# A change to a kernel

A Trainium2 kernel in raw Bass. Each change is traced through the code before it is run; then its result is given, and at the end why.

## The inputs

The reference program's inputs, by name, type and shape:

~~~text
x: float32 [4, 512, 128]
ctx_1024: float32 [4, 32, 128]
mask_BxSxS2_bf1: bool [4, 512, 32]
mask_BxS2_bf1: bool [4, 32]
mask_BxS2_ff1: float32 [4, 32]
L0_xattn_qkv_w: float32 [384, 128]
L0_xattn_qkv_b: float32 [384]
L0_xattn_sa_out_w: float32 [128, 128]
L0_xattn_sa_out_b: float32 [128]
L0_xattn_in_proj_w: float32 [384, 128]
L0_xattn_in_proj_b: float32 [384]
L0_xattn_mha_out_w: float32 [128, 128]
L0_xattn_mha_out_b: float32 [128]
L0_xattn_lin1_w: float32 [512, 128]
L0_xattn_lin1_b: float32 [512]
L0_xattn_lin2_w: float32 [128, 512]
L0_xattn_lin2_b: float32 [128]
L0_xattn_ln1_g: float32 [128]
L0_xattn_ln1_b: float32 [128]
L0_xattn_ln2_g: float32 [128]
L0_xattn_ln2_b: float32 [128]
L0_xattn_ln3_g: float32 [128]
L0_xattn_ln3_b: float32 [128]
L0_ffn_w_switch: float32 [128, 8]
L0_ffn_b_switch: float32 [8]
L0_ffn_w1: float32 [8, 128, 512]
L0_ffn_b1: float32 [8, 512]
L0_ffn_w2: float32 [8, 512, 128]
L0_ffn_b2: float32 [8, 128]
L1_xattn_Wq: float32 [128, 128]
L1_xattn_Wkv: float32 [128, 256]
L1_xattn_Wo: float32 [128, 128]
L1_ffn_slot_query: float32 [1, 16, 128]
L1_ffn_d_Wq: float32 [128, 128]
L1_ffn_d_Wk: float32 [128, 128]
L1_ffn_d_Wv: float32 [128, 128]
L1_ffn_d_Wo: float32 [128, 128]
L1_ffn_d_bq: float32 [128]
L1_ffn_d_bk: float32 [128]
L1_ffn_d_bv: float32 [128]
L1_ffn_d_bo: float32 [128]
L1_ffn_c_Wq: float32 [128, 128]
L1_ffn_c_Wk: float32 [128, 128]
L1_ffn_c_Wv: float32 [128, 128]
L1_ffn_c_Wo: float32 [128, 128]
L1_ffn_c_bq: float32 [128]
L1_ffn_c_bk: float32 [128]
L1_ffn_c_bv: float32 [128]
L1_ffn_c_bo: float32 [128]
L1_ffn_e_ln_g: float32 [16, 128]
L1_ffn_e_ln_b: float32 [16, 128]
L1_ffn_e_W1: float32 [16, 128, 512]
L1_ffn_e_b1: float32 [16, 512]
L1_ffn_e_Wg: float32 [16, 128, 512]
L1_ffn_e_bg: float32 [16, 512]
L1_ffn_e_W2: float32 [16, 512, 128]
L1_ffn_e_b2: float32 [16, 128]
L2_xattn_Wq: float32 [64, 128]
L2_xattn_Wk: float32 [64, 128]
L2_xattn_Wv: float32 [64, 128]
L2_xattn_Wout: float32 [128, 64]
L2_ffn_w_g: float32 [128, 8]
L2_ffn_c_fc: float32 [8, 128, 512]
L2_ffn_c_proj: float32 [8, 512, 128]
L3_xattn_wq: float32 [128, 128]
L3_xattn_bq: float32 [128]
L3_xattn_wk: float32 [128, 128]
L3_xattn_bk: float32 [128]
L3_xattn_wv: float32 [128, 128]
L3_xattn_bv: float32 [128]
L3_xattn_wo: float32 [128, 128]
L3_xattn_bo: float32 [128]
L3_ffn_router_w: float32 [8, 128]
L3_ffn_w1: float32 [8, 128, 256]
L3_ffn_b1: float32 [8, 256]
L3_ffn_w2: float32 [8, 256, 128]
L3_ffn_b2: float32 [8, 128]
~~~

## The kernel

This version passes the check below. Parts that the changes do not touch are left out, as marked.

~~~python
from contextlib import ExitStack
import numpy as np
import concourse.bass as bass
from concourse import mybir
ALU = mybir.AluOpType
ACT = mybir.ActivationFunctionType
AX = mybir.AxisListType
F32 = mybir.dt.float32
BF16 = mybir.dt.bfloat16
F32R = mybir.dt.float32r
U8 = mybir.dt.uint8
U32 = mybir.dt.uint32
P = 128
B = 4
S = 512
D = 128
NK = 32
C = S // P
E = 8
SE = 16
SLOTS = 16
EPS = 1e-5
# ... lines 23 to 25 left out
SKIP = 1e6
BIG = 1e30
ATT = {
# ... lines 29 to 42 left out
def attention(n):
    a = ATT[n]
    return ([("score", n, u) for u in range(a["nu"])] + [("maxima", n)] + [("prob", n, g) for g in range(a["G"])]
            + [("average", n), ("turn", "xn", a["PD"], None, None)])
# ... lines 47 to 64 left out
ACT_SHARE = 2
LAST_TURN = sum(q[0] == "turn" for q in SEQ0 + SEQ1 + SEQ2 + SEQ3) - 1
TURNS_TO_SLOTS = sum(q[0] == "turn" for q in SEQ0 + SEQ1)
def wavefront(make, seq):
    stages = [make[name](*how) if name in make else None for name, *how in seq]
    for step in range(len(stages) + B - 1):
        for t in reversed(range(B)):
            if 0 <= step - t < len(stages) and stages[step - t]:
                stages[step - t](t)
SQUARES = [("L0v", 128), ("L0so", 128), ("L0q", 128), ("L0k", 128), ("L0mv", 128), ("L0o", 128),
# ... lines 75 to 81 left out
COLUMNS = [("L0bv", 1), ("L0bq", 1), ("L0bk", 1), ("L0bl1", 4), ("L3bq", 1), ("L3bk", 1),
# ... lines 83 to 85 left out
ROWS = [("so_b", 128), ("g1", 128), ("b1", 128), ("mo_b", 128), ("g2", 128), ("b2", 128),
        ("l2_b", 128), ("g3", 128), ("b3", 128), ("L0mvb", 128), ("L3vb", 128), ("L3ob", 128),
        ("CBvb", 128), ("CBob", 128), ("Dob", 128), ("sw_b", 8)]
CONSTS = [("ident", 128), ("tri", 128), ("ones", 128), ("first", 8), ("base0", 8), ("base2", 8), ("tokid", 16), ("pos", 5), ("chunk", C)]
for _n, _a in ATT.items():
    CONSTS += [(_n + "_dim", _a["H"]), (_n + "_sel", _a["G"] * _a["H"])]
NEGS = [(_n, _a["R"]) for _n, _a in ATT.items()]
def places(fields):
    at, out = 0, {}
    for name, n in fields:
        out[name] = (at, at + n)
        at += n
    return out, at
SQ_AT, SQ_N = places(SQUARES)
COL_AT, COL_N = places(COLUMNS)
ROW_AT, ROW_N = places(ROWS)
CON_AT, CON_N = places(CONSTS)
NEG_AT, NEG_N = places(NEGS)
# ... lines 104 to 124 left out
def head_signs():
    out = np.zeros((16, NEG_N), np.float32)
    for n, a in ATT.items():
        of = np.arange(a["R"])[None, :] // a["nk"] == np.arange(a["H"])[:, None]
        out[:a["H"], slice(*NEG_AT[n])] = np.where(of, -1.0, 0.0)
    return out
def build(nc, ins, out):
    ctx = ExitStack()
    with ctx:
        def sb(name, shape, dt=F32):
            return ctx.enter_context(nc.sbuf_tensor(name, shape, dt))
        def under(name, shape):
            with nc.sbuf_tensor(name, shape, F32R) as t:
                return t
        def sem(name):
            return ctx.enter_context(nc.semaphore(name))
# ... lines 141 to 148 left out
        qTR = under("qTR", [P, B, S])
        qT = sb("qT", [P, B, S])
        bigR = under("bigR", [P, 4, B, S])
        big = sb("big", [P, 4, B, S])
# ... lines 153 to 169 left out
        RING = 5
        SLOT_BUFS = 10
# ... lines 172 to 176 left out
        KB, KR, VB = {}, {}, {}
# ... lines 178 to 263 left out
        yg = flat[:, 0:4096].rearrange("p (k c d) -> p k c d", k=2, c=B * C)
        ysb = qT[:, :, :].rearrange("p a b -> p (a b)")[:, 0:1280].rearrange("p (g n) -> p g n", g=2)
        tok_d = {"m0": nc.dram_tensor("tok0", (E * CAP0, D + 1), F32, kind="Internal").ap(),
                 "m2": nc.dram_tensor("tok2", (E * CAP2, D + 1), F32, kind="Internal").ap()}
        res_d = {"m0": nc.dram_tensor("res0", (B * S, D), F32, kind="Internal").ap(),
                 "m2": nc.dram_tensor("res2", (2 * B * S, D), F32, kind="Internal").ap()}
        ps = [ctx.enter_context(nc.psum_tensor(f"ps{i}", [P, 512], F32)) for i in range(8)]
# ... lines 271 to 285 left out
        def tile_sems(name):
            return [sem(f"{name}{t}") for t in range(B)]
# ... lines 288 to 293 left out
        qR_ready = sem("qR_ready")
        proj_mm, proj_ready = sem("proj_mm"), sem("proj_ready")
        out_mm = sem("out_mm")
        kv_rep, k_mm, k_sb, v_mm, v_sb, kv_ready = (sem(n) for n in ("kv_rep", "k_mm", "k_sb", "v_mm", "v_sb", "kv_ready"))
# ... lines 298 to 315 left out
        def W(name):
            return sq[:, slice(*SQ_AT[name])]
        def V(name, i=0, n=None):
            lo, hi = COL_AT[name]
            return col[:, lo + i:lo + i + (n or 1)]
        def ROW(name):
            return row[:, slice(*ROW_AT[name])]
        def K(name):
            return con[:, slice(*CON_AT[name])]
        ident = K("ident")
        def bc(ap, shape, axes):
            for i in axes:
                ap = ap.unsqueeze(i)
            return ap.to_broadcast(shape)
        units0 = {"m0": 0, "m2": 4 * E, "m3": 4 * E + 8 * E}
        cols = lambda c: slice(P * c, P * c + P)
        KV = {"L0": 0, "L1": 1, "L2": 2, "CB": 3, "L3": 4}
        keys_in = V("ctxT", 0, B * NK)
        block = ctx.enter_context(nc.Block())
        def slot_w(q):
            i = q % SLOT_BUFS
            return ring[:, i, :] if i < RING else moe_w[:, :, :].rearrange("p a b -> p (a b)")[:, 1536 * (i - RING):1536 * (i - RING + 1)]
        PLACED = {"m0": dict(cap=CAP0, eg=4, ranks=1), "m2": dict(cap=CAP2, eg=1, ranks=2)}
# ... lines 339 to 344 left out
        def probs_T(t, c):
            return big[:, 2:4, t, :].rearrange("p g (c n) -> p g c n", c=C)[:, :, c, :]
        def moe_load(sp, name, w, F, done):
            for e in range(E):
                sp.dma_start(w[:, e, 0:F], ins[name + "w1"][e]).then_inc(done, 16)
                sp.dma_start(w[:, e, F:2 * F].rearrange("p (c n) -> p c n", n=D),
                             ins[name + "w2"][e].rearrange("(c p) n -> p c n", p=P)).then_inc(done, 16)
        def stores(name, experts):
            before = 0 if name == "m0" else 16 * PLACED["m0"]["nb"] * E // 2
            return before + 16 * PLACED[name]["nb"] * experts
# ... lines 355 to 385 left out
            def slot_load(q):
                for j in range(3 * q, 3 * q + 3):
                    w = slot_w(q)[:, 512 * (j % 3):512 * (j % 3) + 512]
                    if j < 2 * SE:
                        sp.dma_start(w, ins[("ew1", "ewg")[j % 2]][j // 2]).then_inc(ld_e[q % SLOT_BUFS], 16)
                    else:
                        sp.dma_start(w.rearrange("p (c n) -> p c n", c=4),
                                     ins["ew2"][j - 2 * SE].rearrange("(c p) n -> p c n", p=P)).then_inc(ld_e[q % SLOT_BUFS], 16)
# ... lines 394 to 412 left out
            for q in range(RING, SLOT_BUFS):
                slot_load(q)
            sp.wait_ge(att_ready, B)
            for b in range(B):
                rows = slice(b * SLOTS, (b + 1) * SLOTS)
                sp.dma_start(eb1[rows, :], ins["eb1"]).then_inc(ld_eb, 16)
                sp.dma_start(ebg[rows, :], ins["ebg"]).then_inc(ld_eb, 16)
            for q in range(SLOT_BUFS, SE):
                sp.wait_ge(ey_use, q - SLOT_BUFS + 1)
                slot_load(q)
            sp.wait_ge(ey_use, SE)
            moe_load(sp, "m2", moe_w, 512, ld_m2)
            placed_traffic("m2", 1)
            moe_load(sp, "m3", w3, 256, ld_m3)
            for t in range(B):
                sp.wait_ge(y_used, E * B + t + 1)
                sp.dma_start(out[t].rearrange("(c p) d -> p c d", p=P), x[:, C * t:C * t + C, :]).then_inc(stored, 16)
            sp.wait_ge(stored, 16 * B)
        @block.tensor
        def _(pe):
            mm = nc.tensor.matmul
            n = dict(turn=0, proj=0, smax=0, att=0, blk=0, g=0, h=0, normed=0, after_average=0)
            source = {"xn": xn, "xs": xs}
            wq = {"L0v": W("L0v"), "L0q": W("L0q"), "L1q": W("L1q"), "Dk": W("Dk"), "CBq": W("CBq"), "L2q": W("L2q"), "L3q": W("L3q")}
            wout = {"L0so": W("L0so"), "L0o": W("L0o"), "L1o": W("L1o"), "CBo": W("CBo"), "L2o": wout2[:, :], "L3o": W("L3o")}
            wr = {k: W(k) for k in ("wr0", "wr2", "wr3")}
            def turn(src, width, affine, fold):
                k = n["turn"]
                n["turn"] += 1
                normed = None if n["after_average"] else n["normed"] - 1
                n["after_average"] = 0
                def stage(t):
                    pe.wait_ge(tok_ready, 4 * k + t + 1)
                    if normed is not None:
                        pe.wait_ge(tok_act, 4 * normed + t + 1)
                    for c in range(C):
                        last = nc.tensor.transpose(ps[2 * t][0:width, cols(c)], source[src][:, C * t + c, 0:width], ident)
                    last.then_inc(turned, 1)
                return stage
            def project(name):
                k = n["turn"] - 1
                n["proj"] += 1
                w = wq[name]
                width = w.shape[1]
                def stage(t):
                    pe.wait_ge(xT_ready, 4 * k + t + 1)
                    mm(ps[2 * t + 1][0:width, :], w, xT[:, t, :], start=True, stop=True).then_inc(proj_mm, 1)
                return stage
            def out_tokens(name):
                w = wout[name]
                width = w.shape[0]
                k = n["proj" if name == "L0so" else "turn"] - 1
                def stage(t):
                    if name == "L0so":
                        pe.wait_ge(proj_ready, 4 * k + t + 1)
                    else:
                        pe.wait_ge(xT_ready, 4 * k + t + 1)
                    src, bank = (qT, 0) if name == "L0so" else (xT, 1)
                    for c in range(C):
                        last = mm(ps[2 * t + bank][:, cols(c)], src[0:width, t, cols(c)], w, start=True, stop=True)
                    last.then_inc(out_mm, 1)
                return stage
            def up(f):
                k, blk = n["turn"] - 1, n["blk"]
                n["blk"] += 1
                def stage(t):
                    if f == 0:
                        pe.wait_ge(xT_ready, 4 * k + t + 1)
                        pe.wait_ge(ld_w2, 32)
                    if f >= 2:
                        pe.wait_ge(blk_sb[t], blk - 1)
                    mm(ps[2 * t + 1 - f % 2][:, :], W("L0l1")[:, cols(f)], xT[:, t, :], start=True, stop=True).then_inc(blk_mm[t], 1)
                return stage
            def down():
                blk = n["blk"]
                def stage(t):
                    pe.wait_ge(blk_sb[t], blk)
                    for c in range(C):
                        for f in range(4):
                            last = mm(ps[2 * t + 1][:, cols(c)], big[:, f, t, cols(c)], W("L0l2")[:, cols(f)], start=f == 0, stop=f == 3)
                    last.then_inc(out_mm, 1)
                return stage
            def score(name, u):
                a = ATT[name]
                R, H, cpu, PD = (a[i] for i in ("R", "H", "cpu", "PD"))
                proj, smax, n_att = n["proj"] - 1, n["smax"], n["att"]
                n["smax"] += 1
                def stage(t):
                    if u == 0:
                        pe.wait_ge(kv_ready, KV[name] + 1)
                        pe.wait_ge(kr_ready, KV[name] + 1)
                        pe.wait_ge(proj_ready, 4 * proj + t + 1)
                        pe.wait_ge(qR_ready, 4 * n_att + t + 1)
                        if name in ("L2", "L3"):
                            pe.wait_ge(masks, 1)
                    if u >= 2:
                        pe.wait_ge(s_max[t], smax - 1)
                    for i in range(cpu):
                        o = ps[2 * t + u % 2][:, i * R:(i + 1) * R]
                        if name == "L3":
                            mm(o, one_r[:, :], bc(m3r[0:1, t, :], [1, H, NK], [1]), start=True, stop=False)
                        if name == "L2":
                            mm(o, one_r[:, :], m2r[0:1, t, :], start=True, stop=False)
                        last = mm(o, qR[0:PD, t, cols(u * cpu + i)], KR[name][0:PD, t, 0:R], start=name not in ("L2", "L3"), stop=True)
                    last.then_inc(s_mm[t], 1)
                return stage
            def maxima(name):
                H, smax = ATT[name]["H"], n["smax"]
                def stage(t):
                    pe.wait_ge(s_max[t], smax)
                    for c in range(C):
                        last = nc.tensor.transpose(ps[2 * t][0:H, cols(c)], mx[:, C * t + c, 0:H], ident)
                    last.then_inc(m_turned, 1)
                n["att"] += 1
                return stage
            def prob(name, g):
                a = ATT[name]
                RB, H, PD = (a[i] for i in ("RB", "H", "PD"))
                att, blk = n["att"] - 1, n["blk"]
                n["blk"] += 1
                def stage(t):
                    if g == 0:
                        pe.wait_ge(mT_ready, 4 * att + t + 1)
                        pe.wait_ge(negs, 1)
                        if name == "L1":
                            pe.wait_ge(masks, 2)
                    if g >= 2:
                        pe.wait_ge(blk_sb[t], blk - 1)
                    o = ps[2 * t + 1 - g % 2][0:RB, :]
                    mm(o, KB[name][0:PD, t, g * RB:(g + 1) * RB], qT[0:PD, t, :], start=True, stop=False)
                    if name == "L1":
                        mm(o, rep2[:, :, :].rearrange("p a b -> p (a b)"), madd_k[:, t * S:(t + 1) * S], start=False, stop=False)
                    mm(o, neg[0:H, NEG_AT[name][0] + g * RB:NEG_AT[name][0] + (g + 1) * RB], mT[0:H, t, :], start=False, stop=True).then_inc(blk_mm[t], 1)
                return stage
            def average(name):
                a = ATT[name]
                RB, G = a["RB"], a["G"]
                wd = a["PD"] + a["H"]
                blk = n["blk"]
                n["after_average"] = 1
                def stage(t):
                    pe.wait_ge(blk_sb[t], blk)
                    for c in range(C):
                        o = ps[2 * t + c // 2][:, (c % 2) * wd:(c % 2 + 1) * wd]
                        for g in range(G):
                            last = mm(o, big[0:RB, g, t, cols(c)], VB[name][0:RB, t, g, 0:wd], start=g == 0, stop=g == G - 1)
                    last.then_inc(av_mm, 1)
                return stage
            def router(name):
                k = n["turn"] - 1
                def stage(t):
                    pe.wait_ge(xT_ready, 4 * k + t + 1)
                    for c in range(C):
                        last = mm(ps[2 * t + 1][:, c * E:(c + 1) * E], xT[:, t, cols(c)], wr[name], start=True, stop=True)
                    last.then_inc(lg_mm, 1)
                return stage
            def values():
                k = n["turn"] - 1
                def stage(t):
                    pe.wait_ge(xT_ready, 4 * k + t + 1)
                    for c in range(C):
                        last = mm(ps[2 * t][:, cols(c)], xT[:, t, cols(c)], W("Dv"), start=True, stop=True)
                    last.then_inc(dv_mm, 1)
                return stage
            def dscore(g):
                proj = n["proj"] - 1
                def stage(t):
                    if g == 0:
                        pe.wait_ge(proj_ready, 4 * proj + t + 1)
                    else:
                        pe.wait_ge(dv_sb, t + 1)
                    mm(ps[2 * t + 1 - g][:, :], qblk[:, 8 * g:8 * g + 8, :].rearrange("p h s -> p (h s)"), qT[:, t, :],
                       start=True, stop=True).then_inc(blk_mm[t], 1)
                n["blk"] += 1
                return stage
            def dturn(g):
                def stage(t):
                    pe.wait_ge(dnorm[t], g + 1)
                    for c in range(C):
                        last = nc.tensor.transpose(ps[2 * t + 1 - g][:, cols(c)], big[:, g, t, cols(c)], ident)
                    last.then_inc(dp_mm[t], 1)
                return stage
            def daverage():
                def stage(t):
                    pe.wait_ge(dp_sb[t], 2)
                    o = ps[2 * t][:, 0:2 * P]
                    for c in range(C):
                        last = mm(o, r[:, C * t + c, :], probs_T(t, c), start=c == 0, stop=c == C - 1)
                    last.then_inc(da_mm, 1)
                return stage
            def scale(where):
                n["normed"] += 1
            def count(name):
                k = 0 if name == "m0" else 1
                def stage(t):
                    pe.wait_ge(oh_ready, 4 * k + t + 1)
                    o = ps[2 * t][:, 0:C * E]
                    mm(o, tri[:, :], oh[:, C * t:C * t + C, :].rearrange("p a b -> p (a b)"), start=True, stop=False)
                    for c in range(C * t + C - 1):
                        later = min(C, C * t + C - 1 - c)
                        last = mm(o[:, (C - later) * E:], ones[:, :], bc(oh[:, c, :], [P, later, E], [1]),
                                  start=False, stop=c == C * t + C - 2)
                    last.then_inc(cum_mm, 1)
                return stage
            make = dict(turn=turn, project=project, out=out_tokens, up=up, down=down, score=score, maxima=maxima, prob=prob,
                        average=average, router=router, values=values, dscore=dscore, dturn=dturn, daverage=daverage, count=count, scale=scale)
            def prepare(name, keys):
                a = ATT[name]
                k = KV[name]
                pe.wait_ge(kv_rep, k + 1)
                mm(ps[0][0:a["PD"], 0:B * a["nk"]], W(name + "k"), keys, start=True, stop=True).then_inc(k_mm, 1)
                wv = W("L0mv") if name == "L0" else W(name + "v")
                for b in range(B):
                    last = mm(ps[1][0:a["RB"], b * a["PD"]:(b + 1) * a["PD"]], rep[:, b, 0:a["RB"]], wv,
                              start=True, stop=True)
                last.then_inc(v_mm, 1)
                pe.wait_ge(k_sb, k + 1)
                pe.wait_ge(v_sb, k + 1)
            def count_second():
                nb = B * C
                for c in range(nb):
                    mm(ps[2][:, 0:(nb + 1) * E], ones[:, :], bc(oh[:, c, :], [P, nb + 1, E], [1]), start=c == 0, stop=False)
                pe.wait_ge(oh_ready, 2 * B + 1)
                o = ps[2][:, E:(nb + 1) * E]
                mm(o, tri[:, :], oh[:, nb:2 * nb, :].rearrange("p a b -> p (a b)"), start=False, stop=False)
                for c in range(nb - 1):
                    last = mm(o[:, (c + 1) * E:], ones[:, :], bc(oh[:, nb + c, :], [P, nb - 1 - c, E], [1]),
                              start=False, stop=c == nb - 2)
                last.then_inc(cum_mm, 1)
            def product(o, high, low, x_high_, x_low_):
                mm(o, high, x_high_, start=True, stop=False)
                mm(o, high, x_low_, start=False, stop=False)
                mm(o, low, x_high_, start=False, stop=True).then_inc(h_mm, 1)
            def placed(name, k, loaded, bias, prepares):
                a = PLACED[name]
                nb, gb, eg, N = a["nb"], a["gb"], a["eg"], a["N"]
# ... lines 649 to 652 left out
                if name == "m0":
                    mm(ps[2][:, 0:SLOTS], W("Dq"), V("sqT", 0, SLOTS), start=True, stop=True).then_inc(dq_mm, 1)
                    pe.wait_ge(qblk_ready, 1)
                for att in prepares:
                    prepare(att, keys_in)
                g0, h0 = n["g"], n["h"]
                pe.wait_ge(loaded, 32 * E)
                if name == "m2":
                    pe.wait_ge(split, 8)
                def turn_group(g):
                    done = sum(1 for q in range(g + 1) if q % 2 == g % 2) + sum(1 for q in range(g0) if q % 2 == g % 2)
                    pe.wait_ge(g_ld[g % 2], 16 * done)
                    if g >= 1:
                        pe.wait_ge(gT_s, g0 + g)
                    for b in range(gb):
                        last = nc.tensor.transpose(ps[b // 4][:, cols(b % 4)], xg[:, g % 2, b * (D + 1):b * (D + 1) + D], ident)
                    last.then_inc(gT_m, 1)
                    n["g"] += 1
# ... lines 671 to 690 left out
                def results(e, units):
                    pe.wait_ge(h_act, units)
                    if e >= 2 or (e >= 1 and nb > 4):
                        pe.wait_ge(gy_sb, k * E + e - (1 if nb <= 4 else 0))
                    for b in range(nb):
                        o = ps[6 + (b // 4 if nb > 4 else e % 2)][:, cols(b % 4)]
                        for f in range(4):
                            last = mm(o, hid[:, e % 2, f, cols(b)], moe_w[:, e, 512 + P * f:512 + P * f + P],
                                      start=f == 0, stop=f == 3 and bias is None)
                        if bias is not None:
                            last = mm(o, ident[0:E, e:e + 1].to_broadcast([E, P]), bias[:, :], start=False, stop=True)
                    last.then_inc(gy_mm, 1)
                turn_group(0)
# ... lines 704 to 709 left out
            def mixture(w, F, loaded, bias):
                FC = F // P
                pe.wait_ge(oh_ready, 2 * B + 2)
                pe.wait_ge(split, 16)
                def hidden(i):
                    e, t = divmod(i, B)
                    if e == 0:
                        pe.wait_ge(x_low, t + 1)
                    for f in range(FC):
                        if i * FC + f >= 6:
                            pe.wait_ge(h_act, n["h"] - 5)
                        product(ps[(i * FC + f) % 6][:, :], w1_high["m3"][:, e, cols(f)], w1_low["m3"][:, e, cols(f)],
                                qTR[:, t, :], xnR[:, t, :])
                        n["h"] += 1
                    return n["h"]
                def outputs(i, units):
                    pe.wait_ge(h_act, units)
                    pe.wait_ge(y_used, B + i - 1)
                    e = i // B
                    for c in range(C):
                        for f in range(FC):
                            last = mm(ps[7 - i % 2][:, cols(c)], big[:, f, i % B, cols(c)],
                                      w[:, e, F + P * f:F + P * f + P], start=f == 0, stop=f == FC - 1)
                    last.then_inc(y_mm, 1)
                units = [hidden(i) for i in range(B)]
                pe.wait_ge(gate_ready, 1)
                nc.tensor.transpose(ps[6][:, 0:P], gate[:, :, :].rearrange("p a b -> p (a b)"), ident).then_inc(gT_mm, 1)
                pe.wait_ge(loaded, 32 * E)
                pe.wait_ge(gT_sb, 1)
                for t in range(B):
                    if t >= 2:
                        pe.wait_ge(y_used, t - 1)
                    mine = slice(C * E * t, C * E * (t + 1))
                    mm(ps[7 - t % 2][:, :], gateT[mine, :], bias[mine, :, :].rearrange("p c d -> p (c d)"),
                       start=True, stop=True).then_inc(gb_mm, 1)
                for i in range(E * B):
                    outputs(i, units[i])
                    if i + B < E * B:
                        units.append(hidden(i + B))
            def slot_experts():
                rows = B * SLOTS
                pe.wait_ge(att_ready, B)
                mm(ps[0][0:rows, 0:D], attT[:, :], W("Do"), start=True, stop=True).then_inc(do_mm, 1)
                pe.wait_ge(h_rows, 1)
                nc.tensor.transpose(ps[1][:, 0:rows], hrow, ident[0:rows, 0:rows]).then_inc(hT_mm, 1)
                pe.wait_ge(hT_ready, 1)
                def unit(j):
                    q = j // 3
                    if j % 3 == 0:
                        pe.wait_ge(ld_e[q % SLOT_BUFS], 48 * (q // SLOT_BUFS + 1))
                    return slot_w(q)[:, 512 * (j % 3):512 * (j % 3) + 512]
                for j in range(2 * SE):
                    e = j // 2
                    last = mm(ps[3 + j % 2][0:rows, :], hTm[:, rows * e:rows * (e + 1)], unit(j), start=e == 0, stop=e == SE - 1)
                    if j == 2 * SE - 1:
                        last.then_inc(e_mm, 1)
                    elif j % 3 == 2:
                        last.then_inc(ey_use, 1)
                pe.wait_ge(e_act, 1)
                for f in range(4):
                    last = nc.tensor.transpose(ps[6][:, rows * f:rows * (f + 1)], uu[:, cols(f)], ident[0:rows, 0:rows])
                last.then_inc(uT_mm, 1)
                pe.wait_ge(uT_ready, 1)
                for e in range(SE):
                    j = 2 * SE + e
                    w = unit(j)
                    for f in range(4):
                        last = mm(ps[5][0:rows, 0:D], uTm[:, f, rows * e:rows * (e + 1)], w[:, cols(f)],
                                  start=e == 0 and f == 0, stop=e == SE - 1 and f == 3)
                    if e == 0:
                        last.then_inc(ey_use, 1)
                    elif j % 3 == 2:
                        last.then_inc(ey_use, 1)
                pe.wait_ge(oT_rows, 1)
                nc.tensor.transpose(ps[7][:, 0:rows], orow[:, :], ident[0:rows, 0:rows]).then_inc(oT_mm, 1)
                pe.wait_ge(oT_ready, 1)
                prepare("CB", oT[:, :, :].rearrange("p b s -> p (b s)"))
            pe.wait_ge(ld_w, 16)
            pe.wait_ge(ld_c, 64)
            prepare("L0", keys_in)
            wavefront(make, SEQ0)
            placed("m0", 0, ld_m0, b2m0, ["L1", "L2"])
            wavefront(make, SEQ1)
            slot_experts()
            wavefront(make, SEQ2)
            placed("m2", 1, ld_m2, None, ["L3"])
            wavefront(make, SEQ3)
            mixture(w3, 256, ld_m3, b2_blocks)
        @block.scalar
        def _(act):
            A = nc.scalar.activation
            n = dict(turn=0, proj=0, blk=0, h=0, moe=0, norm=0, scale=0)
            def turn(src, width, affine, fold):
                k = n["turn"]
                n["turn"] += 1
                def stage(t):
                    act.wait_ge(turned, 4 * k + t + 1)
                    if affine:
                        A(xT[:, t, :], ps[2 * t][:, :], ACT.Identity, bias=V("b" + affine), scale=V("g" + affine)).then_inc(xT_ready, 1)
                    else:
                        A(xT[0:width, t, :], ps[2 * t][0:width, :], ACT.Identity).then_inc(xT_ready, 1)
                        if k == LAST_TURN:
                            A(qTR[:, t, :], ps[2 * t][:, :], ACT.Identity).then_inc(x_high, 1)
                return stage
            def project(name):
                k = n["proj"]
                n["proj"] += 1
                bias = {"L0v": "L0bv", "L0q": "L0bq", "Dk": "Dbk", "CBq": "CBbq", "L3q": "L3bq"}.get(name)
                width = 64 if name == "L2q" else D
                def stage(t):
                    act.wait_ge(proj_mm, 4 * k + t + 1)
                    A(qT[0:width, t, :], ps[2 * t + 1][0:width, :], ACT.Identity, bias=V(bias) if bias else 0.0).then_inc(proj_ready, 1)
                    if name in ("L0q", "L1q", "CBq", "L2q", "L3q"):
                        A(qR[0:width, t, :], ps[2 * t + 1][0:width, :], ACT.Identity,
                          bias=V(bias) if bias else 0.0).then_inc(qR_ready, 1)
                return stage
            def prob(name, g):
                a = ATT[name]
                RB = a["RB"]
                blk = n["blk"]
                n["blk"] += 1
                def stage(t):
                    act.wait_ge(blk_mm[t], blk + 1)
                    if name in ("L2", "L3"):
                        act.wait_ge(masks, 1)
                    bias = m2c[:, t:t + 1] if name == "L2" else m3c[:, t:t + 1] if name == "L3" else 0.0
                    A(big[0:RB, g, t, :], ps[2 * t + 1 - g % 2][0:RB, :], ACT.Exp, bias=bias, scale=a["scale"]).then_inc(blk_sb[t], 1)
                return stage
            def up(f):
                blk = n["blk"]
                n["blk"] += 1
                def stage(t):
                    act.wait_ge(blk_mm[t], blk + 1)
                    A(big[:, f, t, :], ps[2 * t + 1 - f % 2][:, :], ACT.Relu, bias=V("L0bl1", f)).then_inc(blk_sb[t], 1)
                return stage
            def dscore(g):
                blk = n["blk"]
                n["blk"] += 1
                def stage(t):
                    act.wait_ge(dmax[t], g + 1)
                    A(big[:, g, t, :], ps[2 * t + 1 - g][:, :], ACT.Exp, bias=dm[:, t, g:g + 1],
                      scale=ATT["CB"]["scale"], accum_out=dsum[:, t, g:g + 1]).then_inc(blk_sb[t], 1)
                return stage
            def dturn(g):
                def stage(t):
                    act.wait_ge(dp_mm[t], g + 1)
                    A(big[:, 2 + g, t, :], ps[2 * t + 1 - g][:, :], ACT.Identity).then_inc(dp_sb[t], 1)
                return stage
            def stats(added, dst):
                n["norm"] += 1
                return None
            def scale(where):
                k, norm = n["scale"], n["norm"]
                n["scale"] += 1
                src = r if norm in (2, 3, NORM_X3) else x
                dst = {"xn": xn, "xs": xs, "x3": xn}[where]
                def stage(t):
                    act.wait_ge(nm_ready, 4 * k + t + 1)
                    if norm == NORM_X3 + 1 and t < B - 1:
                        act.wait_ge(var_ready[t + 1], norm)
                    for c in range(C * t + C - ACT_SHARE, C * t + C):
                        last = A(dst[:, c, 0:D], src[:, c, :], ACT.Identity, bias=negmean[:, c:c + 1], scale=rstd[:, c:c + 1])
                    last.then_inc(tok_act, 1)
                return stage
            make = dict(stats=stats, scale=scale, turn=turn, project=project, prob=prob, up=up, dscore=dscore, dturn=dturn)
            def round_keys(name):
                a = ATT[name]
                act.wait_ge(kb_ready, KV[name] + 1)
                A(KR[name][0:a["PD"], :, :], KB[name][0:a["PD"], :, :], ACT.Identity).then_inc(kr_ready, 1)
            def chances():
                act.wait_ge(gate_e, n["moe"] + 1)
                A(ga[:, :, :], ga[:, :, :], ACT.Exp).then_inc(gate_ep, 1)
                n["moe"] += 1
            def placed(name, k, fn, bias):
                a = PLACED[name]
                for e in range(E):
                    if e >= 2:
                        act.wait_ge(gy_mm, k * E + e - 1)
                    if name == "m2" and e == 1:
                        round_keys("L3")
                    for f in range(4):
                        for j in range(a["pieces"]):
                            u = n["h"] - units0[name]
                            act.wait_ge(h_mm, n["h"] + 1)
                            A(hid[:, e % 2, f, j * a["N"]:(j + 1) * a["N"]], ps[2 + u % 4][:, 0:a["N"]], fn,
                              bias=V(bias, e * 4 + f) if bias else 0.0).then_inc(h_act, 1)
                            n["h"] += 1
            def mixture(F, fn, bias):
                FC = F // P
                for i in range(E * B):
                    e, t = divmod(i, B)
                    if i == B:
                        act.wait_ge(gT_mm, 1)
                        A(gateT, ps[6][:, 0:P], ACT.Identity).then_inc(gT_sb, 1)
                    for f in range(FC):
                        act.wait_ge(h_mm, n["h"] + 1)
                        if i >= B and f == 0:
                            act.wait_ge(y_mm, i - B + 1)
                        A(big[:, f, i % B, :], ps[(i * FC + f) % 6][:, :], fn,
                          bias=V(bias, e * FC + f)).then_inc(h_act, 1)
                        n["h"] += 1
            act.wait_ge(ld_c, 64)
# ... lines 912 to 929 left out
        def _(dve):
            v = nc.vector
            n = dict(chain=0, out=0, smax=0, att=0, lg=0, norm=0, fold=0, two=0)
            nb = B * C
            def link(i):
                n["chain"] += 1
                i.then_inc(dve_chain, 1)
                dve.wait_ge(dve_chain, n["chain"])
            def chunks(t):
                return slice(C * t, C * t + C)
# ... lines 940 to 945 left out
                def stage(t):
                    tt = chunks(t)
                    if fold:
                        dve.wait_ge(res_ready, 4 * (fold - 1) + t + 1)
                    if added == "out":
                        dve.wait_ge(out_mm, 4 * out_k + t + 1)
                        bank = ps[2 * t + (0 if out_k == 0 else 1)]
                        link(v.tensor_tensor(d[:, tt, :], d[:, tt, :], bank[:, :].rearrange("p (c d) -> p c d", c=C), ALU.add))
                    elif added == "x3":
                        dve.wait_ge(x3_gain, t + 1)
                        dve.wait_ge(b3_in, t + 1)
                        link(v.tensor_tensor(x[:, tt, :], x[:, tt, :], xn[:, tt, :], ALU.add))
                    elif added:
                        fetched(added, t)
                    for c in range(C):
                        i = v.bn_stats(st[:, C * t + c, :], d[:, C * t + c, :])
                    link(i)
                    for c in range(C):
                        i = v.bn_aggr(mv[:, C * t + c, :], st[:, C * t + c, :])
                    i.then_inc(var_ready[t], 1)
                return stage
            def scale(where):
# ... lines 968 to 970 left out
                def stage(t):
                    dve.wait_ge(rstd_ready[t], k)
                    for c in range(C - ACT_SHARE):
                        i = v.tensor_scalar(dst[:, C * t + c, 0:D], src[:, C * t + c, :], mv[:, C * t + c, 0:1],
                                            rstd[:, C * t + c:C * t + c + 1], ALU.subtract, ALU.mult)
                    if where == "x3":
                        i.then_inc(x3_dve, 1)
                        return
                    if where == "xs":
                        i = v.tensor_copy(xs[:, chunks(t), D], K("tokid")[:, chunks(t)])
                    i.then_inc(tok_ready, 1)
                return stage
            def turn(src, width, affine, fold):
                if fold:
                    n["fold"] += 1
                return None
            def score(name, u):
                a = ATT[name]
                R, H, cpu = (a[i] for i in ("R", "H", "cpu"))
                n["smax"] += 1
                smax = n["smax"]
                def stage(t):
                    dve.wait_ge(s_mm[t], smax)
                    c0 = C * t + u * cpu
                    src = ps[2 * t + u % 2][:, 0:cpu * R].rearrange("p (c h k) -> p c h k", c=cpu, h=H)
                    if name == "L1":
                        if t:
                            dve.wait_ge(s_max[t - 1], smax)
                        link(v.tensor_tensor(msc[:, :, :, :], src, bc(madd_t[:, c0:c0 + C, :], [P, C, H, NK], [2]), ALU.add))
                        src = msc[:, :, :, :]
                    v.tensor_reduce(mx[:, c0:c0 + cpu, 0:H], src, AX.X, ALU.max).then_inc(s_max[t], 1)
                return stage
            def maxima(name):
                H, att = ATT[name]["H"], n["att"]
                n["att"] += 1
                def stage(t):
                    dve.wait_ge(m_turned, 4 * att + t + 1)
                    v.tensor_copy(mT[0:H, t, :], ps[2 * t][0:H, :]).then_inc(mT_ready, 1)
                return stage
            def average(name):
                a = ATT[name]
                H, PD, dh = (a[i] for i in ("H", "PD", "dh"))
                wd = PD + H
                att, fold = n["att"] - 1, n["fold"]
                def stage(t):
                    if fold:
                        dve.wait_ge(res_ready, 4 * (fold - 1) + t + 1)
                    dve.wait_ge(av_mm, 4 * att + t + 1)
                    part = lambda j: ps[2 * t + j][:, 0:2 * wd].rearrange("p (c w) -> p c w", c=2)
                    pair_ = lambda j: slice(C * t + 2 * j, C * t + 2 * j + 2)
                    for j in range(2):
                        i = v.reciprocal(rs[:, pair_(j), 0:H], part(j)[:, :, PD:wd])
                    link(i)
                    for j in range(2):
                        i = v.tensor_tensor(xn[:, pair_(j), 0:PD].rearrange("p c (h d) -> p c h d", h=H),
                                            part(j)[:, :, 0:PD].rearrange("p c (h d) -> p c h d", h=H),
                                            bc(rs[:, pair_(j), 0:H], [P, 2, H, dh], [3]), ALU.mult)
                    i.then_inc(tok_ready, 1)
                return stage
            def router(name):
                k = n["lg"]
                n["lg"] += 1
                def stage(t):
                    dve.wait_ge(lg_mm, 4 * k + t + 1)
                    s_ = ps[2 * t + 1][:, 0:C * E].rearrange("p (c e) -> p c e", e=E)
                    if name == "wr0":
                        link(v.tensor_tensor(lg[:, chunks(t), :], s_, bc(ROW("sw_b"), [P, C, E], [1]), ALU.add))
                    else:
                        link(v.tensor_copy(lg[:, chunks(t), :], s_))
                return stage
            def values():
                def stage(t):
                    dve.wait_ge(dv_mm, t + 1)
                    v.tensor_copy(r[:, chunks(t), :], ps[2 * t][:, :].rearrange("p (c d) -> p c d", c=C)).then_inc(dv_sb, 1)
                return stage
            def dscore(g):
                blk = dblk0 + g
                def stage(t):
                    dve.wait_ge(blk_mm[t], blk + 1)
                    link(v.tensor_reduce(dm[:, t, g:g + 1], ps[2 * t + 1 - g][:, :], AX.X, ALU.max))
                    v.tensor_scalar(dm[:, t, g:g + 1], dm[:, t, g:g + 1], -ATT["CB"]["scale"], None, ALU.mult).then_inc(dmax[t], 1)
                return stage
            dblk0 = sum(q[0] in ("prob", "up") for q in SEQ0 + SEQ1)
            def dturn(g):
                def stage(t):
                    dve.wait_ge(blk_sb[t], dblk0 + g + 1)
                    link(v.reciprocal(drs[:, t, g:g + 1], dsum[:, t, g:g + 1]))
                    v.tensor_scalar(big[:, g, t, :], big[:, g, t, :], drs[:, t, g:g + 1], None, ALU.mult).then_inc(dnorm[t], 1)
                return stage
            def daverage():
                def stage(t):
                    dve.wait_ge(da_mm, t + 1)
                    link(v.tensor_tensor(pair[:, :, :], ps[2 * t][:, 0:2 * P].rearrange("p (h s) -> p h s", h=SE),
                                         bc(K("CB_dim"), [P, SE, SLOTS], [2]), ALU.mult))
                    a_ = attT[:, SLOTS * t:SLOTS * (t + 1)]
                    link(v.tensor_reduce(a_, pair[:, :, :].rearrange("p h s -> p s h"), AX.X, ALU.add))
                    v.tensor_scalar(a_, a_, V("Dbv"), None, ALU.add).then_inc(att_ready, 1)
                return stage
            def first_largest(src, dst, kk):
                m = kk.stop - kk.start
                link(v.tensor_reduce(gm[:, kk], src, AX.X, ALU.max))
                link(v.tensor_tensor(gt[:, kk, :], src, bc(gm[:, kk], [P, m, E], [2]), ALU.is_equal))
                link(v.tensor_tensor(gt[:, kk, :], gt[:, kk, :], bc(K("first"), [P, m, E], [1]), ALU.mult))
                link(v.tensor_reduce(gs[:, kk], gt[:, kk, :], AX.X, ALU.max))
                v.tensor_tensor(dst, gt[:, kk, :], bc(gs[:, kk], [P, m, E], [2]), ALU.is_equal).then_inc(oh_ready, 1)
            def places(counted, kk, capacity, base):
                m = kk.stop - kk.start
                v.scalar_tensor_tensor(out=gb[:, kk, :], in0=counted, scalar=float(capacity), in1=oh[:, kk, :],
                                       op0=ALU.is_le, op1=ALU.mult)
                g = gt[:, kk.start % nb:kk.start % nb + m, :]
                link(v.tensor_tensor(g, counted, bc(K(base), [P, m, E], [1]), ALU.add))
                link(v.tensor_tensor(g, g, gb[:, kk, :], ALU.mult))
                link(v.tensor_reduce(slot[:, kk], g, AX.X, ALU.add))
                v.tensor_scalar(to_slot[:, kk], slot[:, kk], SKIP, None, ALU.add).then_inc(idx_ready, 1)
            def choose(name):
                def stage(t):
                    first_largest(lg[:, chunks(t), :], oh[:, chunks(t), :], chunks(t))
                return stage
            def place(name):
                k = 0 if name == "m0" else 1
                def stage(t):
                    dve.wait_ge(cum_mm, 4 * k + t + 1)
                    places(ps[2 * t][:, 0:C * E].rearrange("p (c e) -> p c e", e=E), chunks(t), PLACED[name]["cap"],
                           "base0" if name == "m0" else "base2")
                return stage
            make = dict(choose=choose, place=place, stats=stats, scale=scale, turn=turn, score=score, maxima=maxima, average=average, router=router,
                        values=values, dscore=dscore, dturn=dturn, daverage=daverage)
            def prepared(name):
# ... lines 1099 to 1110 left out
                RB, PD = a["RB"], a["PD"]
# ... lines 1112 to 1118 left out
            def second_largest():
                v.scalar_tensor_tensor(out=lg2[:, :, :], in0=oh[:, 0:nb, :], scalar=-BIG, in1=lg[:, :, :],
                                       op0=ALU.mult, op1=ALU.add)
                v.tensor_tensor(ga[:, :, :], lg[:, :, :], bc(gm[:, :], [P, nb, E], [2]), ALU.subtract).then_inc(gate_e, 1)
                n["two"] += 1
# ... lines 1124 to 1161 left out
            def fetched(name, t):
                ranks = PLACED[name]["ranks"]
                dve.wait_ge(back[t], 16 * (1 if name == "m0" else 3))
                for q in range(ranks):
                    for c in range(C * t, C * t + C):
                        i = v.scalar_tensor_tensor(out=x[:, c, :], in0=yg[:, q, c, :], scalar=wgt[:, nb * q + c:nb * q + c + 1],
                                                   in1=x[:, c, :], op0=ALU.mult, op1=ALU.add)
                    link(i)
            def add_bias_rows():
                for t in range(B):
                    dve.wait_ge(gb_mm, t + 1)
                    v.tensor_tensor(x[:, chunks(t), :], x[:, chunks(t), :],
                                    ps[7 - t % 2][:, :].rearrange("p (c d) -> p c d", c=C), ALU.add).then_inc(y_used, 1)
            def experts():
                for i in range(E * B):
                    e, t = divmod(i, B)
                    dve.wait_ge(y_mm, i + 1)
                    dve.wait_ge(y_used, i + 1)
                    for c in range(C):
                        last = v.scalar_tensor_tensor(out=x[:, C * t + c, :], in0=ps[7 - i % 2][:, cols(c)],
                                                      scalar=gate[:, C * t + c, e:e + 1], in1=x[:, C * t + c, :],
                                                      op0=ALU.mult, op1=ALU.add)
                    last.then_inc(y_used, 1)
# ... lines 1185 to 1293 left out
        def _(pool):
            g_ = nc.gpsimd
            n = dict(norm=0, chain=0, turn=0, scale=0)
            def link(i):
                n["chain"] += 1
                i.then_inc(pool_chain, 1)
                pool.wait_ge(pool_chain, n["chain"])
            def rstd_of(rows, t, width, done):
                tt = slice(C * t, C * t + width)
                link(g_.tensor_scalar(rstd[0:rows, tt], mv[0:rows, tt, 1], EPS, None, ALU.add))
                g_.tensor_tensor(rstd[0:rows, tt], rstd[0:rows, tt], half[0:rows, 0:width], ALU.pow).then_inc(done, 1)
            def stats(added, dst):
                n["norm"] += 1
                k = n["norm"]
                def stage(t):
                    pool.wait_ge(var_ready[t], k)
                    tt = slice(C * t, C * t + C)
                    g_.tensor_scalar(negmean[:, tt], mv[:, tt, 0], -1.0, None, ALU.mult)
                    rstd_of(P, t, C, rstd_ready[t])
                    pool.wait_ge(rstd_ready[t], k)
                    g_.tensor_tensor(negmean[:, tt], negmean[:, tt], rstd[:, tt], ALU.mult).then_inc(nm_ready, 1)
                return stage
            def turn(src, width, affine, fold):
                k = n["turn"]
                n["turn"] += 1
# ... lines 1319 to 1321 left out
                def stage(t):
                    pool.wait_ge(tok_ready, 4 * k + t + 1)
                    pool.wait_ge(tok_act, 4 * normed + t + 1)
                    tt = slice(C * t, C * t + C)
                    over = lambda ap: bc(ap, [P, C, D], [1])
                    if fold == "so":
                        i = g_.tensor_tensor(r[:, tt, :], xn[:, tt, :], over(ROW("so_b")), ALU.add)
                    elif fold in ("mo", "l2"):
                        link(g_.tensor_tensor(r[:, tt, :], xn[:, tt, :], over(ROW("g" + affine)), ALU.mult))
                        i = g_.tensor_tensor(r[:, tt, :], r[:, tt, :], over(ROW("b" + affine)), ALU.add)
                    else:
                        i = g_.tensor_tensor(x[:, tt, :], x[:, tt, :], over(ROW(fold + "ob")), ALU.add)
                    i.then_inc(res_ready, 1)
                return stage
            def scale(where):
                n["scale"] += 1
            def gain():
                k = n["scale"] - 1
                def stage(t):
                    pool.wait_ge(x3_dve, t + 1)
                    pool.wait_ge(tok_act, 4 * k + t + 1)
                    tt = slice(C * t, C * t + C)
                    g_.tensor_tensor(xn[:, tt, :], xn[:, tt, :], bc(ROW("g3"), [P, C, D], [1]), ALU.mult).then_inc(x3_gain, 1)
                return stage
            def up(f):
                if f != 1:
                    return None
                def stage(t):
                    tt = slice(C * t, C * t + C)
                    g_.tensor_tensor(x[:, tt, :], x[:, tt, :], bc(ROW("b3"), [P, C, D], [1]), ALU.add).then_inc(b3_in, 1)
                return stage
            def maxima(name):
                if name not in ("CB", "L3"):
                    return None
                mix, w, width, loaded = ("m2", moe_w, 512, ld_m2) if name == "CB" else ("m3", w3, 256, ld_m3)
                def stage(t):
                    if t == 0:
                        pool.wait_ge(loaded, 32 * E)
                    for e in (2 * t, 2 * t + 1):
                        link(g_.tensor_copy(w1_high[mix][:, e, :], w[:, e, 0:width]))
                        g_.tensor_tensor(w1_low[mix][:, e, :], w[:, e, 0:width], w1_high[mix][:, e, :].bitcast(F32),
                                         ALU.subtract).then_inc(split, 1)
                return stage
            def router(name):
                if name != "wr3":
                    return None
                def stage(t):
                    pool.wait_ge(x_high, t + 1)
                    g_.tensor_tensor(xnR[:, t, :], xT[:, t, :], qTR[:, t, :].bitcast(F32), ALU.subtract).then_inc(x_low, 1)
                return stage
            def send(name, j):
                g_.indirect_dma_start(out=tok_d[name], out_offset=bass.IndirectOffsetOnAxis(ap=to_slot[:, j:j + 1], axis=0),
                                      in_=xs[:, j % (B * C), :], in_offset=None, bounds_check=E * PLACED[name]["cap"] - 1,
                                      oob_is_err=False).then_inc(sent, 16)
            def place(name):
                k = 0 if name == "m0" else 1
                def stage(t):
                    if t == 0:
                        pool.wait_ge(cleared, 64)
                    pool.wait_ge(idx_ready, 4 * k + t + 1)
                    for c in range(C * t, C * t + C):
                        send(name, c)
                return stage
            make = dict(gain=gain, place=place, stats=stats, scale=scale, turn=turn, up=up, maxima=maxima, router=router)
            def repeat(name, keys):
                a = ATT[name]
                k = KV[name]
                if k >= 1:
                    pool.wait_ge(v_mm, k)
                g_.tensor_copy(rep[:, :, 0:a["RB"]].rearrange("p b (h k) -> p b h k", h=a["hb"]),
                               bc(keys, [P, B, a["hb"], a["nk"]], [2])).then_inc(kv_rep, 1)
# ... lines 1393 to 1411 left out
            def deliver(name, seen):
                a = PLACED[name]
                for e in range(E):
                    pool.wait_ge(gy_sb, seen * E + e + 1)
                    for b in range(a["nb"]):
                        at = (40 if seen else 0) + e * a["nb"] + b
                        g_.indirect_dma_start(out=res_d[name], out_offset=bass.IndirectOffsetOnAxis(ap=dest[:, at:at + 1], axis=0),
                                              in_=ysb[:, e % 2, cols(b)], in_offset=None, bounds_check=a["ranks"] * B * S - 1,
                                              oob_is_err=False).then_inc(gy_st[e % 2], 16)
# ... lines 1421 to 1455 left out
def kernel(**inputs):
# ... lines 1457 to 1459 left out
    T = lambda a: a.T
# ... lines 1461 to 1513 left out
    for name, a in given.items():
        a = np.ascontiguousarray(a)
        arrays[f"in_{name}"] = a
        ins[name] = nc.dram_tensor(f"in_{name}", a.shape, mybir.dt.from_np(a.dtype), kind="ExternalInput").ap()
    out = nc.dram_tensor("out_x", (B, S, D), F32, kind="ExternalOutput").ap()
# ... lines 1519 to 1522 left out
~~~

## The check

Each version is built for the chip and then run in the instruction-level simulator with its race detector on. The run must end, and the outputs must be finite and agree with the reference within bounds. A version can fail by a data race, a semaphore race, a deadlock, NaN or inf, wrong values, a read of memory that it has not written, or a refusal by the build. The simulator fills memory that was never written with NaN and refuses most reads of bytes that still belong to an earlier tile.

## Change 1, to the kernel above

~~~diff
--- before.py
+++ after.py
@@ -495,13 +495,12 @@
             def score(name, u):
                 a = ATT[name]
                 R, H, cpu, PD = (a[i] for i in ("R", "H", "cpu", "PD"))
-                proj, smax, n_att = n["proj"] - 1, n["smax"], n["att"]
+                smax, n_att = n["smax"], n["att"]
                 n["smax"] += 1
                 def stage(t):
                     if u == 0:
                         pe.wait_ge(kv_ready, KV[name] + 1)
                         pe.wait_ge(kr_ready, KV[name] + 1)
-                        pe.wait_ge(proj_ready, 4 * proj + t + 1)
                         pe.wait_ge(qR_ready, 4 * n_att + t + 1)
                         if name in ("L2", "L3"):
                             pe.wait_ge(masks, 1)
@@ -528,11 +527,12 @@
             def prob(name, g):
                 a = ATT[name]
                 RB, H, PD = (a[i] for i in ("RB", "H", "PD"))
-                att, blk = n["att"] - 1, n["blk"]
+                att, blk, proj = n["att"] - 1, n["blk"], n["proj"] - 1
                 n["blk"] += 1
                 def stage(t):
                     if g == 0:
                         pe.wait_ge(mT_ready, 4 * att + t + 1)
+                        pe.wait_ge(proj_ready, 4 * proj + t + 1)
                         pe.wait_ge(negs, 1)
                         if name == "L1":
                             pe.wait_ge(masks, 2)
@@ -818,10 +818,10 @@
                 width = 64 if name == "L2q" else D
                 def stage(t):
                     act.wait_ge(proj_mm, 4 * k + t + 1)
-                    A(qT[0:width, t, :], ps[2 * t + 1][0:width, :], ACT.Identity, bias=V(bias) if bias else 0.0).then_inc(proj_ready, 1)
                     if name in ("L0q", "L1q", "CBq", "L2q", "L3q"):
                         A(qR[0:width, t, :], ps[2 * t + 1][0:width, :], ACT.Identity,
                           bias=V(bias) if bias else 0.0).then_inc(qR_ready, 1)
+                    A(qT[0:width, t, :], ps[2 * t + 1][0:width, :], ACT.Identity, bias=V(bias) if bias else 0.0).then_inc(proj_ready, 1)
                 return stage
             def prob(name, g):
                 a = ATT[name]
~~~

### Trace

1. Hunks in order.
 - PE `score`: the line `pe.wait_ge(proj_ready, 4 * proj + t + 1)` leaves the `u == 0` branch; `proj` leaves the tuple. The stage touches qR, KR and banks `ps[2 * t + u % 2]`.
 - PE `prob`: `proj = n["proj"] - 1` is added, and at `g == 0` the wait on `proj_ready`. The stage reads qT and writes `ps[2 * t + 1 - g % 2]`.
 - ACT `project`: the qR activation (increments `qR_ready`) now precedes the qT activation (increments `proj_ready`). Both read `ps[2 * t + 1]`.

2. Does `prob` see a finished qT? The reader is `mm(o, KB[name]..., qT[0:PD, t, :], ...)`. At g=0 PE waits `proj_ready` at 4·proj+t+1. In `attention(n)` no project stands between score and prob, so `n["proj"] - 1` has the value that `score` formerly took. For t=0 the target is 4·proj+1, for t=3 it is 4·proj+4. Later g follow on the same PE queue. qT is covered by `pe.wait_ge(proj_ready, 4 * proj + t + 1)`.

3. Does `score` see a finished qR? Its operand is `qR[0:PD, t, cols(u * cpu + i)]`, and `qR_ready` is incremented by the activation that writes it. The names incrementing it are L0q, L1q, CBq, L2q, L3q, one per attention; `n_att` rises once per `maxima`, giving targets 1..4, 5..8 and so on to 20. The count stands.

4. Does the reorder break a former reader of qT or qR? `out_tokens("L0so")` waits `proj_ready`, as does `dscore(0)`; L0v and Dk issue only the qT activation. Neither depends on the order of the pair. For earlier score reads of qR, the current project's `proj_mm` comes later on the PE queue, and ACT waits for it first. No trouble here.

5. The removed wait also guarded a PSUM bank. ACT reads `ps[2 * t + 1]` twice. The old `proj_ready` and `qR_ready` waits covered both reads. After the change only the first read, into qR, is covered at u=0. Which score unit writes `ps[2 * t + 1]`? With `o = ps[2 * t + u % 2]...`, u=0 writes 2t and u=1 writes 2t+1. The u=1 stage has no wait: `if u == 0` and `if u >= 2` both exclude it.

6. Can wavefront order close it by another wait? Tiles run in reverse inside a step. For t=0, u=1 shares a step with t=1, u=0, which runs first and waits `qR_ready` at 4·n_att+2. That increment comes from qR of tile 1, issued on ACT after qT of tile 0. ScalarE's queue is strict FIFO, as the Trainium skill says, so tile 0 has an intervening wait on later ACT work; t=1 and t=2 likewise have tiles 2 and 3.

7. Tile 3 has no tile 4. At step s, PE runs t=3 u=0 after `qR_ready` reaches 4·n_att+4, then tiles 2, 1 and 0 at later stages. At step s+1, t=3 u=1 runs first and writes `ps[7]`. What did PE wait for in between? Tile 2 at u=1: nothing. Tile 1 at u=2 or maxima: `s_max[1]`, from DVE. Tile 0 at u=3, maxima or prob 0: `s_max[0]`, or `mT_ready`, `negs` and `proj_ready` at 4·proj+1, the last of which is tile 0's qT only. None needs the qT activation of tile 3. That activation, `A(qT[0:width, t, :], ps[2 * t + 1][0:width, :], ...)`, can still be reading `ps[7]` while `mm` writes `ps[7]`.

8. Does u=1 occur? The `ATT` table is left out. The guard `if u >= 2` and the bank choice `u % 2` are written for several units. L1 reads as one unit, since its slice is `madd_t[:, c0:c0 + C, ...]` with `msc` holding C chunks. For single-unit attentions the next writer of bank 2t+1 is prob g=0, closed by its new wait. The finding needs one attention with nu of 2 or more, which the code strongly implies.

9. Severity: TensorE writing and ScalarE reading one bank and quadrant at once raises `PSUM_COLLISION` by the Trainium skill, and the qT values could become scores. Nothing orders the two accesses, so a race detector need not see an actual overlap.

10. Weighing: qT and qR data reads are well covered; no shapes, space or new operands change. All counts can still be reached, so no hang arises. The one fault is the lost write-after-read guard on bank `2 * t + 1` for t=3 at u=1. The forecast is a data race on `ps[7]`, reported before any value comparison.

Verdict before the run: it fails with a data race (chance of passing: 6 in 100).

### Result

The version failed with a data race.

~~~text
PsumBankConflict: PSUM bank conflict (core 0): PE WRITE(ps7) and the earlier Activation READ(ps7) both use PSUM bank 7, partitions 0-31, and nothing orders them: the earlier instruction is Activation instruction #37 and engine PE is only synchronized with Activation instructions through #36.
Prior Instruction I-3212 : ACT Activation out=[dt.float32@qT_set+1536:[[2048, 128], [1, 512]]] in=[dt.float32@ps7_set:[[512, 128], [1, 512]], dt.float32@col_set+1:[[210, 128], [1, 1]], 1, 0] func=ActivationFunctionType.Identity  update:S[proj_ready]++1
Current Instruction I-381 :  PE Matmult out=[dt.float32@ps7_set:[[512, 128], [1, 256]]] in=[dt.float32r@kr_set+768:[[1024, 128], [1, 256]], dt.float32r@bigR_set+7936:[[8192, 128], [1, 128]]] start_tensor_calc=True stop_tensor_calc=True tile_size=(128, 128) tile_position=(0, 0) 
~~~

## Trying a fix

Step 7 found it. Prior I-3212 is tile 3's qT activation (`qT_set+1536`, 3·512) reading `ps7`; current I-381 is `score` at u=1, qR offset 7936. PE is synchronized through Activation #36, not #37. The u=1 write needs its own `proj_ready` wait.

~~~diff
--- before.py
+++ after.py
@@ -496,5 +496,5 @@
                 a = ATT[name]
                 R, H, cpu, PD = (a[i] for i in ("R", "H", "cpu", "PD"))
-                smax, n_att = n["smax"], n["att"]
+                proj, smax, n_att = n["proj"] - 1, n["smax"], n["att"]
                 n["smax"] += 1
                 def stage(t):
@@ -505,4 +505,6 @@
                         if name in ("L2", "L3"):
                             pe.wait_ge(masks, 1)
+                    if u == 1:
+                        pe.wait_ge(proj_ready, 4 * proj + t + 1)
                     if u >= 2:
                         pe.wait_ge(s_max[t], smax - 1)
~~~

At u=1 PE now waits for tile t's qT activation, the last ACT read of `ps[2 * t + 1]`, before its first write there. Unit 0 still needs only `qR_ready`, and single-unit attentions keep the wait in `prob`. ACT issues that activation after `proj_mm`, which precedes the score, so no cycle arises. The increments stay four per project. The remaining risk is a hidden ordering in left-out lines, which seems small. Chance of passing: 94 in 100.

The patched version passed the check.

The run confirms that the restored order at u=1 satisfies the check; the patched version was not run on a chip. It cures the fault: the missing order of unit 1's write after the same tile's qT copy was the fault itself. "Unit 0 still needs only `qR_ready`" is false: `kv_ready`, `kr_ready` and, for L2 and L3, `masks` are waited for too.

## Why change 1 failed

The deciding rule, from the message and the Trainium skill's PSUM page: different engines may not touch one bank and quadrant together. Before the change the u=0 wait on `proj_ready` covered the qT copy's bank read, and so did `qR_ready`, whose activation came later. On the chip, overlap raises `PSUM_COLLISION` and can corrupt the qT read, so the missing order is a real hazard (not run).

The trace in hindsight. Steps 5 to 7 decided it, and they hold: the lost guard on the second bank read, unit 1 without a wait, and tile 3 without a later tile's `qR_ready` wait. Step 8 rested on the left-out `ATT` table. The message settles that doubt: a score matmul writes the odd bank, which takes an odd unit, likely of L0 by the bias column of the earlier activation. Step 6 rested on ScalarE's FIFO order, and the checker's count "through #36" treats Activation instructions the same way. The patched version keeps the wait in `prob`.

To carry over. When a wait is moved later or two readers of one PSUM bank are reordered, list every access the old wait covered, including bank reads by the signalling engine, and find the next writer of that bank for the last tile of a wavefront too.
